# A change to a kernel

A Trainium2 kernel in raw Bass. Each change is traced through the code before it is run; then its result is given, and at the end why.

## The inputs

The reference program's inputs, by name, type and shape:

~~~text
x: float32 [16, 128, 256]
ctx_1024: float32 [16, 128, 256]
L0_xattn_wq: float32 [256, 256]
L0_xattn_bq: float32 [256]
L0_xattn_wk: float32 [256, 256]
L0_xattn_bk: float32 [256]
L0_xattn_wv: float32 [256, 256]
L0_xattn_bv: float32 [256]
L0_ffn_Wg: float32 [256, 8]
L0_ffn_bg: float32 [8]
L0_ffn_W1: float32 [8, 256, 1024]
L0_ffn_b1: float32 [8, 1024]
L0_ffn_W2: float32 [8, 1024, 256]
L0_ffn_b2: float32 [8, 256]
~~~

## The kernel

This version passes the check below. Parts that the changes do not touch are left out, as marked.

~~~python
from contextlib import ExitStack
import concourse.bass as bass
from concourse import mybir
P = 128
ALU = mybir.AluOpType
ACT = mybir.ActivationFunctionType
AX_X = mybir.AxisListType.X
F32 = mybir.dt.float32
F16 = mybir.dt.float16
BF16 = mybir.dt.bfloat16
I32 = mybir.dt.int32
def build_xattn_moe(nc, x, ctx_in, wq, bq, wk, bk, wv, bv, wg, bg, w1, b1, w2, b2, out):
    NB, S, D = x.shape
    NE, _, F = w1.shape
    HEADS = 16
    HD = D // HEADS
    DC = D // P
# ... lines 18 to 22 left out
    U = 4
    NU = NB // U
    N = NB * S
    TPE = N // P
    ITEM = 2 * P
    ROW = D + NE
    SKIP = 2 * N
    SCALE = 1.0 / HD ** 0.5
    TOPK = 2
    assert S == P and NU >= 2 and NE == 8
    x_v = x.rearrange("b s d -> s b d")
    out_v = out
    out_rows = out.rearrange("b s d -> (b s) d")
    w1_v = w1.rearrange("e (c p) f -> e p c f", p=P)
    w2_v = w2.rearrange("e (c p) d -> e p c d", p=P)
    table = nc.dram_tensor("token_table", [N, ROW], F32).ap()
    table_v = table.rearrange("(b s) d -> b s d", s=S)
    with ExitStack() as stack:
        def sb(name, shape, dt=F32):
            return stack.enter_context(nc.sbuf_tensor(name, shape, dt))
        def sem(name):
            return stack.enter_context(nc.semaphore(name))
        ident = sb("ident", [P, P])
        head_mask = sb("head_mask", [P, HC])
        earlier = sb("earlier", [P, P], BF16)
        ones_bf = sb("ones_bf", [P, P], BF16)
# ... lines 49 to 51 left out
        iota_i = sb("iota_i", [P, P], I32)
        codes_i = sb("codes_i", [P, U, NE], I32)
        tok_i = sb("tok_i", [P, NB], I32)
        tok1 = sb("tok1", [P, NB])
        minus_half = sb("minus_half", [P, NB])
        wq_sb = sb("wq_sb", [P, DC, D])
        wk_sb = sb("wk_sb", [P, DC, D])
        wv_sb = sb("wv_sb", [P, DC, D])
        wg_sb = sb("wg_sb", [P, DC, NE])
        bv_bc = sb("bv_bc", [P, D])
        bg_bc = sb("bg_bc", [P, NE])
        b2_bc = sb("b2_bc", [P, NE, D])
# ... lines 64 to 66 left out
        x_all = sb("x_all", [P, NB, D])
        ctx_sb = sb("ctx_sb", [P, D])
# ... lines 69 to 73 left out
        xn = sb("xn", [P, D])
        xcT = sb("xcT", [P, 2 * DC, P])
# ... lines 76 to 83 left out
        att = sb("att", [P, D])
        x1 = sb("x1", [P, D])
        stats2 = sb("stats2", [P, 6])
        mv2 = sb("mv2", [P, 2])
        vare2 = sb("vare2", [P, 1])
        rstd2 = sb("rstd2", [P, 1])
# ... lines 90 to 95 stand in the diff
        eq = sb("eq", [P, U, NE])
        t4 = sb("t4", [P, 4, U])
# ... lines 98 to 103 stand in the diff
        picked = sb("picked", [P, U, NE], BF16)
        before = sb("before", [P, U, NE], BF16)
        run = sb("run", [P, NE], BF16)
        rank = sb("rank", [P, TOPK, U])
        rank_i = sb("rank_i", [P, TOPK, U], I32)
        tile_i = sb("tile_i", [P, TOPK, U], I32)
        slot_i = sb("slot_i", [P, TOPK, U], I32)
        slot_f = sb("slot_f", [P, TOPK, U])
        col_f = sb("col_f", [P, TOPK, U])
        hot_s = sb("hot_s", [P, TOPK * U, P], F16)
        hot_c = sb("hot_c", [P, TOPK * U, P], F16)
        ids = sb("ids", [P, NE * TPE])
        ids_f = sb("ids_f", [P, NE * TPE])
        ids_get = sb("ids_get", [P, NE * TPE], I32)
        ids_put = sb("ids_put", [P, NE * TPE], I32)
        cnt_f = sb("cnt_f", [P, NE])
        cnt_i = sb("cnt_i", [P, NE], I32)
        items = sb("items", [P, NE], I32)
# ... lines 122 to 127 stand in the diff
        rows1 = sb("rows1", [P, ROW])
        rows = [rows0, rows1]
        cw_next = sb("cw_next", [P, 2, NE])
        cw_now = sb("cw_now", [P, 2, NE])
        xT = sb("xT", [P, DC, ITEM])
        hT = sb("hT", [P, FC, ITEM])
        yb = sb("yb", [P, 2, D])
        yw0 = sb("yw0", [P, D])
        yw1 = sb("yw1", [P, D])
# ... lines 137 to 142 stand in the diff
        small_in = sem("bias_rows_loaded")
        bcast_in = sem("broadcast_biases_loaded")
        consts = sem("constants_built")
        pool_step = sem("pool_step")
        bias_ps = sem("biases_transposed")
# ... lines 148 to 151 left out
        xcT_ps = sem("xcT_in_psum")
        xcT_sb = sem("xcT_in_sbuf")
# ... lines 154 to 174 left out
        xn2T_sb = sem("xn2T_in_sbuf")
        lg_ps = sem("logits_in_psum")
        lg_read = sem("logits_read")
        lg_s = sem("logits_shifted")
        ex_s = sem("router_exp_done")
# ... lines 180 to 185 stand in the diff
        ids_s = sem("ids_added")
        run_s = sem("totals_done")
        cnt_ps = sem("counts_in_psum")
        lists = sem("lists_ready")
        w_in = [sem("ffn_weights0_loaded"), sem("ffn_weights1_loaded")]
# ... lines 191 to 193 left out
        xt_sb = sem("item_in_sbuf")
        h_ps = sem("hidden_in_psum")
        h_sb = sem("hidden_in_sbuf")
        y_ps = sem("y_in_psum")
        y_b = sem("y_biased")
# ... lines 199 to 205 stand in the diff
            if not isinstance(value, int):
                if eng.engine not in wait_registers:
                    wait_registers[eng.engine] = eng.alloc_register(f"wait_value_{len(wait_registers)}")
                eng.reg_mov(wait_registers[eng.engine], value)
                value = wait_registers[eng.engine]
            eng.wait_ge(consts, 1)
            eng.wait_ge(signal, value)
        def groups(eng, body):
            body(0, False)
            with eng.Fori(1, NU - 1) as q:
                body(q, False)
            body(NU - 1, True)
        @block.sync
        def _(sp):
            sp.dma_start(x_all[:, 0:U, :], x_v[:, 0:U, :]).then_inc(x_in[0], 16)
            sp.dma_start(ctx_sb[:], ctx_in[0]).then_inc(ctx_s, 16)
            sp.dma_start(x_all[:, U:, :], x_v[:, U:, :]).then_inc(x_in[1], 16)
# ... lines 223 to 228 stand in the diff
                    sp.wait_ge(x1_s, b + 1)
                    sp.dma_start(out_v[bass.ds(b, 1)].rearrange("o s d -> (o s) d"), x1[:]).then_inc(x1_out, 16)
                    sp.wait_ge(xn2_s, b + 1)
                    sp.dma_start(table_v[bass.ds(b, 1), :, 0:D].rearrange("o s d -> (o s) d"),
                                 xn2[:]).then_inc(xn2_out, 16)
                    if not (last and u >= U - 3):
# ... lines 235 to 244 stand in the diff
            sp.wait_ge(lists, 1)
            done = sp.alloc_register("sp_items_done")
            sp.reg_mov(done, 0)
            with sp.Fori(0, NE // 2 - 1) as pair:
                for par in range(2):
                    n = sp.value_load(items[0:1, bass.ds(pair * 2 + par, 1)], min_val=1, max_val=N // ITEM)
                    sp.reg_add(done, done, n)
                    sp.wait_ge(y_ps, sp.snap(done))
                    e = pair * 2 + (par + 2)
                    sp.dma_start(w1_sb[par][:], w1_v[bass.ds(e, 1)].rearrange("o p c f -> (o p) c f")
                                 ).then_inc(w_in[par], 16)
                    sp.dma_start(w2_sb[par][:], w2_v[bass.ds(e, 1)].rearrange("o p c d -> (o p) c d")
                                 ).then_inc(w_in[par], 16)
            for par in range(2):
# ... lines 259 to 267 stand in the diff
                pe.wait_ge(ctx_s, (b + 1) * 16)
                if isinstance(b, int) and b == 0:
                    pass
                else:
                    pe.wait_ge(v_sb, b)
                for j in range(2 * DC):
                    src = xn if j < DC else ctx_sb
                    m = pe.transpose(ps[:, MB, j * P:(j + 1) * P], src[:, (j % DC) * P:(j % DC + 1) * P], ident[:])
                m.then_inc(xcT_ps, 1)
                pe.wait_ge(xcT_sb, b + 1)
                if isinstance(b, int) and b == 0:
                    pe.wait_ge(wts_in, 64)
                for j in range(2 * DC):
                    w = wq_sb if j < DC else wk_sb
                    src = 0 if j < DC else DC
                    for c in range(DC):
                        m = pe.matmul(ps[:, OB, j * P:(j + 1) * P], w[:, c, (j % DC) * P:(j % DC + 1) * P],
                                      xcT[:, src + c, :], start=(c == 0), stop=(c == DC - 1))
                m.then_inc(qk_ps, 1)
                for c in range(DC):
                    m = pe.matmul(ps[:, MB, 0:D], xcT[:, DC + c, :], wv_sb[:, c, :],
                                  start=(c == 0), stop=(c == DC - 1))
                m.then_inc(v_ps, 1)
            def scores(b):
                pe.wait_ge(qk_sb, b + 1)
                for c in range(DC):
                    pe.wait_ge(kmask_s, b * DC + c + 1)
                    for g in range(HC // GH):
                        m = pe.matmul(ps[:, c * (HC // GH) + g, :], qkT[:, c, :],
                                      kmask[:, c, g * GH:(g + 1) * GH, :], start=True, stop=True)
                    m.then_inc(s_ps, 1)
            def turn_probs(b, g):
# ... lines 300 to 302 left out
                elif g == 1 and not (isinstance(b, int) and b == 0):
                    pe.wait_ge(lg_read, b)
                for i in range(GH):
                    m = pe.transpose(ps[:, PT + g % 2, i * P:(i + 1) * P], probs[:, g * GH + i, :], ident[:])
                m.then_inc(pT_ps, 1)
            def times_v(b, g, more1):
                pe.wait_ge(pT_act if g % 2 else pT_dve, b * (NG // 2) + g // 2 + 1)
                if g == 0:
                    pe.wait_ge(v_sb, b + 1)
                    if more1:
                        pe.wait_ge(qk_sb, b + 2)
                for i in range(GH):
                    m = pe.matmul(ps[i * VW:(i + 1) * VW, OB, g * P:(g + 1) * P],
# ... lines 316 to 318 left out
            def body(q, last):
                for u in range(U):
                    b = q * U + u
                    more1 = not (last and u >= U - 1)
                    more2 = not (last and u >= U - 2)
                    turn_probs(b, 0)
                    turn_probs(b, 1)
                    for g in range(NG):
                        times_v(b, g, more1)
                        if g + 2 < NG:
                            turn_probs(b, g + 2)
                    if more1:
                        scores(b + 1)
                    pe.wait_ge(o_sb, b + 1)
                    for g in range(NG):
# ... lines 334 to 339 stand in the diff
                        m = pe.transpose(ps[:, PT + 1, c * P:(c + 1) * P], xn2[:, c * P:(c + 1) * P], ident[:])
                    m.then_inc(xn2T_ps, 1)
                    pe.wait_ge(xn2T_sb, b + 1)
                    for c in range(DC):
# ... lines 344 to 360 stand in the diff
            prep(0)
# ... lines 362 to 367 stand in the diff
            pe.reg_mov(g, 1)
            chunks = pe.alloc_register("pe_chunks")
            pe.reg_mov(chunks, 0)
            def turn_item(k):
                pe.wait_ge(gat, k * 32)
                pe.wait_ge(xt_sb, k)
                for half in range(2):
                    for c in range(DC):
                        m = pe.transpose(ps[:, OB, c * ITEM + half * P:c * ITEM + (half + 1) * P],
                                         rows[half][:, c * P:(c + 1) * P], ident[:])
# ... lines 378 to 380 left out
            with pe.Fori(0, NE // 2) as pair:
                for par in range(2):
                    n = pe.value_load(items[0:1, bass.ds(pair * 2 + par, 1)], min_val=1, max_val=N // ITEM)
                    wait_alone(pe, w_in[par], pair * 32 + 32)
                    with pe.Fori(0, n) as _i:
                        k = pe.snap(g)
                        hc = pe.snap(chunks)
                        pe.wait_ge(xt_sb, k + 1)
                        for f in range(FC):
                            if f >= 4:
                                pe.wait_ge(h_sb, hc + f - 3)
                            for c in range(DC):
                                m = pe.matmul(ps[:, f % 4, 0:ITEM], w1_sb[par][:, c, f * P:(f + 1) * P],
# ... lines 394 to 400 stand in the diff
                                m = pe.matmul(ps[:, PT + half, 0:D], hT[:, f, half * P:(half + 1) * P],
                                              w2_sb[par][:, f, :], start=(f == 0), stop=(f == FC - 1))
                        m.then_inc(y_ps, 1)
                        pe.reg_add(g, g, 1)
                        pe.reg_add(chunks, chunks, FC)
        @block.scalar
        def _(act):
# ... lines 408 to 413 left out
            act.dma_start(wg_sb[:], wg.rearrange("(c p) n -> p c n", p=P)).then_inc(wts_in, 16)
            act.dma_start(bv_bc[:], bv.partition_broadcast(P)).then_inc(bcast_in, 16)
            act.dma_start(bg_bc[:], bg.partition_broadcast(P)).then_inc(bcast_in, 16)
            act.dma_start(b2_bc[:], b2.partition_broadcast(P)).then_inc(bcast_in, 16)
# ... lines 418 to 425 stand in the diff
                                           bias=negmax[:, h:h + 1])
                        if h % GH == GH - 1:
                            m.then_inc(exp_s, 1)
            def body(q, last):
                for u in range(U):
                    b = q * U + u
                    for g in (1, 3):
                        act.wait_ge(pT_ps, b * NG + g + 1)
                        if g == 3:
                            act.wait_ge(pv_s, b * NG + 2)
                        act.copy(pT[:, 1, :, :], ps[:, PT + 1, :].rearrange("p (i n) -> p i n", i=GH)
                                 ).then_inc(pT_act, 1)
# ... lines 438 to 450 stand in the diff
            with act.Fori(0, NE) as e:
                n = act.value_load(items[0:1, bass.ds(e, 1)], min_val=1, max_val=N // ITEM)
                with act.Fori(0, n) as _i:
                    k = act.snap(g)
                    for f in range(FC):
                        act.wait_ge(h_ps, k + f + 1)
                        act.activation(hT[:, f, :], ps[:, f % 4, 0:ITEM], ACT.Gelu_apprx_tanh,
                                       bias=bias_cols[:, bass.ds(e * FC + f, 1)]).then_inc(h_sb, 1)
# ... lines 459 to 465 stand in the diff
                step[0] += 1
                m.then_inc(dve_step, 1)
            def settle(own=False):
                if own:
                    wait_alone(dve, dve_step, base[0] + step[0])
                else:
                    dve.wait_ge(dve_step, base[0] + step[0])
            def ln1_stats(q):
                for u in range(U):
                    did(dve.bn_stats(stats[:, u, :],
                                     x_all[:, bass.ds(q * U + u, 1), :].rearrange("p o d -> p (o d)")))
# ... lines 477 to 480 left out
                did(dve.tensor_copy(mean[:, bass.ds(q * U, U)], mv[:, :, 0:1].rearrange("p b o -> p (b o)")))
                dve.tensor_scalar(vare[:, bass.ds(q * U, U)], mv[:, :, 1:2].rearrange("p b o -> p (b o)"),
                                  1e-5, None, ALU.add).then_inc(stats_done, 1)
            def normalise(b, q):
                dve.wait_ge(rstd_done, q + 1)
                if isinstance(b, int) and b == 0:
                    pass
                else:
                    dve.wait_ge(xcT_ps, b)
# ... lines 490 to 498 stand in the diff
                    dve.wait_ge(s_ps, b * DC)
                    dve.wait_ge(kmask_s, b * DC)
                dve.tensor_tensor(qkT[:], ps[:, OB, :].rearrange("p (j n) -> p j n", j=2 * DC),
                                  bias_cols[:, NE * FC:NBR].unsqueeze(2).to_broadcast([P, 2 * DC, P]),
                                  ALU.add).then_inc(qk_sb, 1)
            def copy_v(b):
                dve.wait_ge(v_ps, b + 1)
                if not (isinstance(b, int) and b == 0):
                    dve.wait_ge(pv_s, b * NG)
                dve.tensor_tensor(v_ext[:, :, 0:HD], ps[:, MB, 0:D].rearrange("p (h n) -> p h n", h=HEADS),
                                  bv_bc[:].rearrange("p (h n) -> p h n", h=HEADS), ALU.add).then_inc(v_sb, 1)
            def row_max(b, c):
                dve.wait_ge(s_ps, b * DC + c + 1)
                if c == 0 and not (isinstance(b, int) and b == 0):
                    dve.wait_ge(exp_s, b * NG)
                nb = HC // GH
                dve.tensor_reduce(negmax[:, c * HC:(c + 1) * HC],
                                  ps[:, c * nb:(c + 1) * nb, :].rearrange("p g (h n) -> p (g h) n", h=GH),
# ... lines 517 to 523 stand in the diff
                for u in range(U):
                    b = q * U + u
                    more1 = not (last and u >= U - 1)
                    more2 = not (last and u >= U - 2)
                    if more2:
                        normalise(b + 2, q if u < U - 2 else q + 1)
                    for g in (0, 2):
                        dve.wait_ge(pT_ps, b * NG + g + 1)
                        if g == 2:
# ... lines 533 to 541 stand in the diff
                    settle()
                    did(dve.tensor_tensor(att[:].rearrange("p (h n) -> p h n", h=HEADS), o_v[:, :, 0:HD],
                                          inv_sum[:].unsqueeze(2).to_broadcast([P, HEADS, HD]), ALU.mult))
                    settle()
                    if not (isinstance(q, int) and q == 0 and u == 0):
                        dve.wait_ge(x1_out, b * 16)
                    dve.tensor_tensor(x1[:], att[:], x_all[:, bass.ds(b, 1), :].rearrange("p o d -> p (o d)"),
                                      ALU.add).then_inc(x1_s, 1)
                    dve.wait_ge(x1_s, b + 1)
                    did(dve.bn_stats(stats2[:], x1[:]))
                    settle(own=True)
# ... lines 553 to 578 stand in the diff
                did(dve.reciprocal(t4[:, 2, :], t4[:, 1, :]))
                settle()
                did(dve.tensor_tensor(pr[:], ex[:], bc(t4[:, 2, :]), ALU.mult))
                settle()
                src = pr
                for k in range(TOPK):
                    did(dve.tensor_reduce(top[:, k, :], src[:], AX_X, ALU.max))
                    settle()
                    did(dve.tensor_tensor(eq[:], src[:], bc(top[:, k, :]), ALU.is_equal))
                    settle()
                    did(dve.tensor_tensor(eq[:], eq[:], codes[:], ALU.mult))
                    settle()
                    did(dve.tensor_reduce(code[:, k, :], eq[:], AX_X, ALU.max))
                    settle()
                    did(dve.tensor_tensor(onehot[:, k], codes[:], bc(code[:, k, :]), ALU.is_equal))
                    settle()
                    if k == 0:
                        did(dve.scalar_tensor_tensor(pr2[:], onehot[:, 0], -2.0, pr[:], ALU.mult, ALU.add))
                        settle()
                        src = pr2
                if not (isinstance(q, int) and q == 0):
                    dve.wait_ge(rank_ps, q)
                did(dve.tensor_tensor(picked[:], onehot[:, 0], onehot[:, 1], ALU.add))
                did(dve.tensor_copy(before[:, 0, :], run[:]))
                settle()
                for u in range(1, U):
# ... lines 605 to 610 stand in the diff
                settle()
                did(dve.reciprocal(t4[:, 2, :], t4[:, 3, :]))
                settle()
                did(dve.tensor_tensor(wtop[:], top[:], t4[:, 2:3, :].to_broadcast([P, TOPK, U]), ALU.mult))
                settle()
                did(dve.tensor_tensor(ohw[:].rearrange("p k u e -> p (k u) e"),
                                      onehot[:].rearrange("p k u e -> p (k u) e"),
                                      wtop[:].rearrange("p k u -> p (k u)").unsqueeze(2).to_broadcast([P, TOPK * U, NE]),
                                      ALU.mult))
                settle()
# ... lines 621 to 633 stand in the diff
                did(dve.tensor_scalar(tile_i[:], rank_i[:], 7, None, ALU.arith_shift_right))
                did(dve.tensor_scalar(slot_i[:], rank_i[:], P - 1, None, ALU.bitwise_and))
                settle()
                did(dve.tensor_copy(slot_f[:], slot_i[:]))
                did(dve.scalar_tensor_tensor(col_f[:], code[:], -float(TPE), tile_i[:], ALU.mult, ALU.add))
                settle()
                for k in range(TOPK):
                    for u in range(U):
                        dve.tensor_scalar(hot_s[:, k * U + u, :], iota_s[:], slot_f[:, k, u:u + 1], None, ALU.is_equal)
# ... lines 643 to 650 stand in the diff
            settle()
            did(dve.memset(v_ext[:, :, HD:HD + 1], 1.0))
            dve.wait_ge(x_in[0], 16)
            ln1_stats(0)
            dve.wait_ge(bias_ps, 1)
            did(dve.tensor_copy(bias_cols[:], ps[:, PT, 0:NBR]))
            dve.wait_ge(bcast_in, 48)
# ... lines 658 to 670 stand in the diff
            def counted(q, last):
# ... lines 672 to 679 stand in the diff
            dve.wait_ge(cnt_ps, 1)
            dve.wait_ge(run_s, 1)
            did(dve.tensor_scalar(cnt_f[:], ps[:, PT + 1, 0:NE], float(ITEM - 1), None, ALU.add))
            settle()
            did(dve.tensor_copy(cnt_i[:], cnt_f[:]))
            settle()
            did(dve.tensor_scalar(cnt_i[:], cnt_i[:], ITEM.bit_length() - 1, None, ALU.arith_shift_right))
            settle()
            did(dve.tensor_scalar(items[:], cnt_i[:], 1.0, None, ALU.max))
            did(dve.tensor_scalar(ids_get[:], ids[:], -1.0, 0.0, ALU.add, ALU.max))
# ... lines 690 to 698 stand in the diff
            dve.reg_mov(g, 1)
            def take_item(k):
                dve.wait_ge(xt_ps, k)
                for half in range(2):
                    dve.tensor_copy(cw_next[:, half, :], rows[half][:, D:ROW])
# ... lines 704 to 710 stand in the diff
                n = dve.value_load(items[0:1, bass.ds(e, 1)], min_val=1, max_val=N // ITEM)
# ... lines 712 to 718 stand in the diff
                    dve.wait_ge(y_ps, k)
                    for half in range(2):
                        m = dve.tensor_tensor(yb[:, half, :], ps[:, PT + half, 0:D],
# ... lines 722 to 728 stand in the diff
                    m.then_inc(y_s, 1)
                    dve.reg_add(g, g, 1)
        @block.gpsimd
        def _(pool):
            n = [0]
            def did(m):
                n[0] += 1
                m.then_inc(pool_step, 1)
            def settle():
                pool.wait_ge(pool_step, n[0])
            did(pool.memset(ident[:], 0.0))
            did(pool.memset(head_mask[:], SCALE))
            did(pool.memset(ones_bf[:], 1.0))
            did(pool.memset(minus_half[:], -0.5))
            did(pool.iota(iota_i[:], pattern=[[1, P]], base=0, channel_multiplier=0))
            did(pool.iota(codes_i[:], pattern=[[0, U], [-1, NE]], base=NE, channel_multiplier=0))
            did(pool.iota(tok_i[:], pattern=[[P, NB]], base=1, channel_multiplier=1))
            settle()
            did(pool.affine_select(out=ident[:], in_=ident[:], compare_op=ALU.not_equal, fill=1.0, base=0,
                                   pattern=[[-1, P]], channel_multiplier=1))
            did(pool.affine_select(out=earlier[:], in_=ones_bf[:], compare_op=ALU.is_gt, fill=0.0, base=0,
                                   pattern=[[1, P]], channel_multiplier=-1))
            did(pool.affine_select(out=head_mask[:], in_=head_mask[:], compare_op=ALU.is_ge, fill=0.0, base=0,
                                   pattern=[[-HD, HC]], channel_multiplier=1))
            did(pool.tensor_copy(iota_s[:], iota_i[:]))
            did(pool.tensor_copy(codes[:], codes_i[:]))
            did(pool.tensor_copy(tok1[:], tok_i[:]))
            settle()
            did(pool.tensor_scalar(iota_c[:], iota_s[:], -float(NE * TPE), None, ALU.add))
# ... lines 758 to 764 stand in the diff
                                   ).then_inc(rstd_done, 1)
            def mask_keys(b):
                pool.wait_ge(qk_sb, b + 1)
                for c in range(DC):
                    pool.tensor_tensor(kmask[:, c, :, :], qkT[:, DC + c:DC + c + 1, :].to_broadcast([P, HC, P]),
                                       head_mask[:].unsqueeze(2).to_broadcast([P, HC, P]), ALU.mult
                                       ).then_inc(kmask_s, 1)
            def body(q, last):
                if not last:
                    ln1_rstd(q + 1)
                for u in range(U):
                    b = q * U + u
                    pool.wait_ge(var2_s, b + 1)
                    pool.tensor_tensor(rstd2[:], vare2[:], minus_half[:, 0:1], ALU.pow).then_inc(rstd2_s, 1)
# ... lines 779 to 794 stand in the diff
                for half in range(2):
# ... lines 796 to 810 stand in the diff
                    k = pool.snap(g)
                    col = e * TPE + i * 2
                    wait_alone(pool, xt_sb, k)
# ... lines 814 to 828 stand in the diff
def kernel(**inputs):
    import numpy as _np
    import concourse.bacc as _bacc
    from concourse import mybir as _mybir
# ... lines 833 to 844 left out
~~~

## The check

Each version is built for the chip and then run in the instruction-level simulator with its race detector on. The run must end, and the outputs must be finite and agree with the reference within bounds. A version can fail by a data race, a semaphore race, a deadlock, NaN or inf, wrong values, a read of memory that it has not written, or a refusal by the build. The simulator fills memory that was never written with NaN and refuses most reads of bytes that still belong to an earlier tile.

## Change 1, to the kernel above

~~~diff
--- before.py
+++ after.py
@@ -90,6 +90,7 @@
         xn2 = sb("xn2", [P, D])
         xn2T = sb("xn2T", [P, DC, P])
         lg = sb("lg", [P, U, NE])
+        lgs = sb("lgs", [P, U, NE])
         ex = sb("ex", [P, U, NE])
         pr = sb("pr", [P, U, NE])
         pr2 = sb("pr2", [P, U, NE])
@@ -98,6 +99,7 @@
         top = sb("top", [P, TOPK, U])
         code = sb("code", [P, TOPK, U])
         onehot = sb("onehot", [P, TOPK, U, NE])
+        ohr = sb("ohr", [P, TOPK, U, NE])
         ohw = sb("ohw", [P, TOPK, U, NE])
         wtop = sb("wtop", [P, TOPK, U])
         cw = sb("cw", [P, U, NE])
@@ -122,6 +124,7 @@
         w1_sb = [sb(f"w1_sb{i}", [P, DC, F]) for i in range(2)]
         w2_sb = [sb(f"w2_sb{i}", [P, FC, D]) for i in range(2)]
         get_idx = sb("get_idx", [P, 2], I32)
+        put_new = sb("put_new", [P, 2], I32)
         put_next = sb("put_next", [P, 2], I32)
         put_idx = sb("put_idx", [P, 2], I32)
         rows0 = sb("rows0", [P, ROW])
@@ -137,6 +140,7 @@
         yw = [yw0, yw1]
         ps = stack.enter_context(nc.psum_tensor("ps", [P, 8, 512], F32))
         PT, OB, MB = 4, 6, 7
+        RK = D
         x_in = [sem("x_in_first"), sem("x_in_rest")]
         ctx_s = sem("ctx_loaded")
         wts_in = sem("attn_weights_loaded")
@@ -180,6 +184,7 @@
         cw_s = sem("combine_weights_done")
         cw_out = sem("combine_weights_stored")
         pick_s = sem("choices_done")
+        rank_read = sem("ranks_read")
         rank_ps = sem("ranks_in_psum")
         hot_s_done = sem("onehots_done")
         ids_ps = sem("ids_in_psum")
@@ -199,7 +204,7 @@
         y_s = sem("y_scaled")
         cw_moved = sem("cw_moved")
         put_s = sem("rows_added")
-        pstep2 = sem("pool_step2")
+        put_q = sem("put_queue_moved")
         block = stack.enter_context(nc.Block())
         wait_registers = {}
         def wait_alone(eng, signal, value):
@@ -223,6 +228,10 @@
             for b in range(2):
                 sp.wait_ge(xcT_ps, b + 1)
                 sp.dma_start(ctx_sb[:], ctx_in[b + 1]).then_inc(ctx_s, 16)
+            def store_cw(q):
+                sp.wait_ge(cw_s, q + 1)
+                sp.dma_start(table_v[bass.ds(q * U, U), :, D:ROW].rearrange("b s e -> s b e"),
+                             cw[:]).then_inc(cw_out, 16)
             def body(q, last):
                 for u in range(U):
                     b = q * U + u
@@ -235,10 +244,10 @@
                         sp.wait_ge(xcT_ps, b + 3)
                         sp.dma_start(ctx_sb[:], ctx_in[bass.ds(b + 3, 1)].rearrange("o s d -> (o s) d")
                                      ).then_inc(ctx_s, 16)
-                sp.wait_ge(cw_s, q + 1)
-                sp.dma_start(table_v[bass.ds(q * U, U), :, D:ROW].rearrange("b s e -> s b e"),
-                             cw[:]).then_inc(cw_out, 16)
+                    if u == 3 and not (isinstance(q, int) and q == 0):
+                        store_cw(q - 1)
             groups(sp, body)
+            store_cw(NU - 1)
             sp.wait_ge(x1_out, NB * 16)
             sp.wait_ge(xn2_out, NB * 16)
             sp.wait_ge(cw_out, NU * 16)
@@ -259,9 +268,21 @@
                 n = sp.value_load(items[0:1, NE - 2 + par:NE - 1 + par], min_val=1, max_val=N // ITEM)
                 sp.reg_add(done, done, n)
             total = sp.snap(done)
-            wait_alone(sp, put_s, (total + 1) * 32)
+            wait_alone(sp, put_s, (total + 3) * 32)
         @block.tensor
         def _(pe):
+            def rank_group(q):
+                pe.wait_ge(pick_s, q + 1)
+                rk = ps[:, MB, RK:RK + U * NE]
+                pe.matmul(rk, earlier[:], picked[:].rearrange("p u e -> p (u e)"), start=True, stop=False)
+                pe.matmul(rk, ones_bf[:], before[:].rearrange("p u e -> p (u e)"), start=False, stop=True
+                          ).then_inc(rank_ps, 1)
+            def place_ids(q):
+                pe.wait_ge(hot_s_done, q + 1)
+                for k in range(TOPK * U):
+                    m = pe.matmul(ps[:, MB, 384:512], hot_s[:, k, :], hot_c[:, k, :],
+                                  start=(k == 0), stop=(k == TOPK * U - 1))
+                m.then_inc(ids_ps, 1)
             def prep(b):
                 pe.wait_ge(consts, 1)
                 pe.wait_ge(xn_done, b + 1)
@@ -334,6 +355,10 @@
                         m = pe.transpose(ps[:, PT, g * P:(g + 1) * P], oT_sb[:, g, :], ident[:])
                     m.then_inc(o_ps, 1)
                     if more2:
+                        if u == 2 and not (isinstance(q, int) and q == 0):
+                            pe.wait_ge(rank_read, q)
+                        if u == 3 and not (isinstance(q, int) and q == 0):
+                            pe.wait_ge(ids_s, q)
                         prep(b + 2)
                     pe.wait_ge(xn2_s, b + 1)
                     for c in range(DC):
@@ -344,17 +369,10 @@
                         m = pe.matmul(ps[:, PT + 1, D + u * NE:D + (u + 1) * NE], xn2T[:, c, :], wg_sb[:, c, :],
                                       start=(c == 0), stop=(c == DC - 1))
                     m.then_inc(lg_ps, 1)
-                pe.wait_ge(pick_s, q + 1)
-                rk = ps[:, PT + 1, 320:320 + U * NE]
-                pe.matmul(rk, earlier[:], picked[:].rearrange("p u e -> p (u e)"), start=True, stop=False)
-                pe.matmul(rk, ones_bf[:], before[:].rearrange("p u e -> p (u e)"), start=False, stop=True
-                          ).then_inc(rank_ps, 1)
-                pe.wait_ge(hot_s_done, q + 1)
-                for k in range(TOPK * U):
-                    m = pe.matmul(ps[:, PT + 1, 384:512], hot_s[:, k, :], hot_c[:, k, :],
-                                  start=(k == 0), stop=(k == TOPK * U - 1))
-                m.then_inc(ids_ps, 1)
-                wait_alone(pe, ids_s, q + 1)
+                    if u == 1 and not (isinstance(q, int) and q == 0):
+                        rank_group(q - 1)
+                    if u == 2 and not (isinstance(q, int) and q == 0):
+                        place_ids(q - 1)
             pe.wait_ge(consts, 1)
             pe.wait_ge(small_in, 48)
             pe.transpose(ps[:, PT, 0:NBR], bias_rows[:], ident[0:NBR, 0:NBR]).then_inc(bias_ps, 1)
@@ -362,6 +380,8 @@
             scores(0)
             prep(1)
             groups(pe, body)
+            rank_group(NU - 1)
+            place_ids(NU - 1)
             pe.wait_ge(run_s, 1)
             pe.matmul(ps[:, PT + 1, 0:NE], ones_bf[:], run[:], start=True, stop=True).then_inc(cnt_ps, 1)
             g = pe.alloc_register("pe_item")
@@ -394,7 +414,7 @@
                                               xT[:, c, :], start=(c == 0), stop=(c == DC - 1))
                             m.then_inc(h_ps, 1)
                         turn_item(k + 1)
-                        pe.wait_ge(y_s, k)
+                        pe.wait_ge(y_s, k + 1)
                         for f in range(FC):
                             pe.wait_ge(h_sb, hc + f + 1)
                             for half in range(2):
@@ -418,8 +438,14 @@
             for par in range(2):
                 act.dma_start(w1_sb[par][:], w1_v[par]).then_inc(w_in[par], 16)
                 act.dma_start(w2_sb[par][:], w2_v[par]).then_inc(w_in[par], 16)
-            def exp_probs(b):
-                for c in range(DC):
+            def copy_xcT(b):
+                act.wait_ge(xcT_ps, b + 1)
+                act.copy(xcT[:], ps[:, MB, :].rearrange("p (j n) -> p j n", j=2 * DC)).then_inc(xcT_sb, 1)
+            def router_exp(q):
+                act.wait_ge(lg_s, q + 1)
+                act.activation(ex[:], lgs[:], ACT.Exp).then_inc(ex_s, 1)
+            def exp_probs(b, chunks=range(DC)):
+                for c in chunks:
                     act.wait_ge(max_s, b * DC + c + 1)
                     for h in range(c * HC, (c + 1) * HC):
                         m = act.activation(probs[:, h, :], ps[:, h // GH, (h % GH) * P:(h % GH + 1) * P], ACT.Exp,
@@ -438,13 +464,20 @@
                     act.wait_ge(pv_s, (b + 1) * NG)
                     act.copy(oT_sb[:], ps[:, OB, :].rearrange("p (g n) -> p g n", g=NG)).then_inc(o_sb, 1)
                     if not (last and u >= U - 1):
-                        exp_probs(b + 1)
+                        exp_probs(b + 1, [0])
+                    if not (last and u >= U - 2):
+                        copy_xcT(b + 2)
+                    if not (last and u >= U - 1):
+                        exp_probs(b + 1, range(1, DC))
                     act.wait_ge(xn2T_ps, b + 1)
                     act.copy(xn2T[:], ps[:, PT + 1, 0:D].rearrange("p (c n) -> p c n", c=DC)).then_inc(xn2T_sb, 1)
-                act.wait_ge(lg_s, q + 1)
-                act.activation(ex[:], lg[:], ACT.Exp).then_inc(ex_s, 1)
+                    if u == 0 and not (isinstance(q, int) and q == 0):
+                        router_exp(q - 1)
+            copy_xcT(0)
             exp_probs(0)
+            copy_xcT(1)
             groups(act, body)
+            router_exp(NU - 1)
             g = act.alloc_register("act_chunks")
             act.reg_mov(g, 0)
             act.wait_ge(lists, 1)
@@ -459,7 +492,7 @@
                     act.reg_add(g, g, FC)
         @block.vector
         def _(dve):
-            PER_GROUP = 2 * U + 1 + 4 * U + 33
+            PER_GROUP = 2 * U + 1 + 4 * U + 31
             step = [0]
             base = [0]
             def did(m):
@@ -490,9 +523,6 @@
                 dve.tensor_scalar(xn[:], x_all[:, bass.ds(b, 1), :].rearrange("p o d -> p (o d)"),
                                   mean[:, bass.ds(b, 1)], rstd[:, bass.ds(b, 1)],
                                   ALU.subtract, ALU.mult).then_inc(xn_done, 1)
-            def copy_xcT(b):
-                dve.wait_ge(xcT_ps, b + 1)
-                dve.tensor_copy(xcT[:], ps[:, MB, :].rearrange("p (j n) -> p j n", j=2 * DC)).then_inc(xcT_sb, 1)
             def copy_qk(b):
                 dve.wait_ge(qk_ps, b + 1)
                 if not (isinstance(b, int) and b == 0):
@@ -517,7 +547,7 @@
                                   AX_X, ALU.max, negate=True).then_inc(max_s, 1)
             def body(q, last):
                 step[0] = 0
-                base[0] = first_steps + q * PER_GROUP
+                base[0] = first_steps + (q * PER_GROUP if isinstance(q, int) and q == 0 else q * PER_GROUP - 31)
                 if not last:
                     dve.wait_ge(x_in[1], 16)
                     ln1_stats(q + 1)
@@ -533,9 +563,12 @@
                             dve.wait_ge(pv_s, b * NG + 1)
                         dve.tensor_copy(pT[:, 0, :, :], ps[:, PT, :].rearrange("p (i n) -> p i n", i=GH)
                                         ).then_inc(pT_dve, 1)
+                    if not (isinstance(q, int) and q == 0):
+                        (no_route, no_route, route_ranks, route_add)[u](q - 1)
                     if more1:
                         copy_v(b + 1)
-                        row_max(b + 1, 0)
+                        for c in range(DC):
+                            row_max(b + 1, c)
                     dve.wait_ge(o_ps, b + 1)
                     o_v = ps[:, PT, :].rearrange("p (h w) -> p h w", w=VW)
                     did(dve.reciprocal(inv_sum[:], o_v[:, :, HD:HD + 1].rearrange("p h o -> p (h o)")))
@@ -553,26 +586,28 @@
                     did(dve.bn_aggr(mv2[:], stats2[:]))
                     settle()
                     dve.tensor_scalar(vare2[:], mv2[:, 1:2], 1e-5, None, ALU.add).then_inc(var2_s, 1)
-                    if more1:
-                        row_max(b + 1, 1)
                     dve.wait_ge(rstd2_s, b + 1)
                     if not (isinstance(q, int) and q == 0 and u == 0):
                         dve.wait_ge(xn2_out, b * 16)
                     dve.tensor_scalar(xn2[:], x1[:], mv2[:, 0:1], rstd2[:], ALU.subtract, ALU.mult).then_inc(xn2_s, 1)
                     if more2:
-                        copy_xcT(b + 2)
                         copy_qk(b + 2)
+                    if not (isinstance(q, int) and q == 0):
+                        (route_softmax, route_choose, route_place, no_route)[u](q - 1)
                     dve.wait_ge(lg_ps, b + 1)
                     dve.tensor_tensor(lg[:, u, :], ps[:, PT + 1, D + u * NE:D + (u + 1) * NE], bg_bc[:], ALU.add
                                       ).then_inc(lg_read, 1)
-                route(q)
             def bc(ap):
                 return ap.unsqueeze(2).to_broadcast([P, U, NE])
-            def route(q):
+            def no_route(q):
+                pass
+            def route_softmax(q):
                 dve.wait_ge(lg_read, (q + 1) * U)
                 did(dve.tensor_reduce(t4[:, 0, :], lg[:], AX_X, ALU.max))
                 settle()
-                dve.tensor_tensor(lg[:], lg[:], bc(t4[:, 0, :]), ALU.subtract).then_inc(lg_s, 1)
+                dve.tensor_tensor(lgs[:], lg[:], bc(t4[:, 0, :]), ALU.subtract).then_inc(lg_s, 1)
+                dve.wait_ge(lg_s, q + 1)
+            def route_choose(q):
                 dve.wait_ge(ex_s, q + 1)
                 did(dve.tensor_reduce(t4[:, 1, :], ex[:], AX_X, ALU.add))
                 settle()
@@ -605,6 +640,14 @@
                     did(dve.tensor_tensor(before[:, u, :], before[:, u - 1, :], picked[:, u - 1, :], ALU.add))
                     settle()
                 dve.tensor_tensor(run[:], before[:, U - 1, :], picked[:, U - 1, :], ALU.add).then_inc(pick_s, 1)
+            def route_ranks(q):
+                dve.wait_ge(rank_ps, q + 1)
+                rk = ps[:, MB, RK:RK + U * NE].rearrange("p (u e) -> p u e", u=U)
+                for k in range(TOPK):
+                    m = dve.tensor_tensor(ohr[:, k], onehot[:, k], rk, ALU.mult)
+                m.then_inc(rank_read, 1)
+                dve.wait_ge(rank_read, q + 1)
+            def route_place(q):
                 did(dve.tensor_tensor(t4[:, 3, :], top[:, 0, :], top[:, 1, :], ALU.add))
                 settle()
                 did(dve.tensor_scalar(t4[:, 3, :], t4[:, 3, :], 1e-8, None, ALU.add))
@@ -621,13 +664,7 @@
                 if not (isinstance(q, int) and q == 0):
                     dve.wait_ge(cw_out, q * 16)
                 dve.tensor_tensor(cw[:], ohw[:, 0], ohw[:, 1], ALU.add).then_inc(cw_s, 1)
-                dve.wait_ge(rank_ps, q + 1)
-                rk = ps[:, PT + 1, 320:320 + U * NE].rearrange("p (u e) -> p u e", u=U)
-                dve.wait_ge(cw_s, q + 1)
-                for k in range(TOPK):
-                    did(dve.tensor_tensor(ohw[:, k], onehot[:, k], rk, ALU.mult))
-                settle()
-                did(dve.tensor_reduce(rank[:], ohw[:], AX_X, ALU.add))
+                did(dve.tensor_reduce(rank[:], ohr[:], AX_X, ALU.add))
                 settle()
                 did(dve.tensor_copy(rank_i[:], rank[:]))
                 settle()
@@ -643,8 +680,9 @@
                         m = dve.tensor_scalar(hot_c[:, k * U + u, :], iota_c[:], col_f[:, k, u:u + 1],
                                               tok1[:, bass.ds(q * U + u, 1)], ALU.is_equal, ALU.mult)
                 m.then_inc(hot_s_done, 1)
+            def route_add(q):
                 dve.wait_ge(ids_ps, q + 1)
-                dve.tensor_tensor(ids[:], ids[:], ps[:, PT + 1, 384:512], ALU.add).then_inc(ids_s, 1)
+                dve.tensor_tensor(ids[:], ids[:], ps[:, MB, 384:512], ALU.add).then_inc(ids_s, 1)
             did(dve.memset(v_ext[:], 0.0))
             did(dve.memset(ids[:], 0.0))
             did(dve.memset(run[:], 0.0))
@@ -658,13 +696,11 @@
             dve.wait_ge(consts, 1)
             settle()
             normalise(0, 0)
-            copy_xcT(0)
             copy_qk(0)
             copy_v(0)
             normalise(1, 0)
             for c in range(DC):
                 row_max(0, c)
-            copy_xcT(1)
             copy_qk(1)
             first_steps = step[0]
             counts = []
@@ -672,8 +708,9 @@
                 body(q, last)
                 counts.append(step[0])
             groups(dve, counted)
-            assert counts[0] == PER_GROUP, counts
-            step_end = base[0] + step[0]
+            assert counts[1] == PER_GROUP, counts
+            for part in (route_softmax, route_choose, route_ranks, route_place, route_add):
+                part(NU - 1)
             dve.wait_ge(ids_s, NU)
             dve.wait_ge(pick_s, NU)
             dve.tensor_copy(cnt_f[:], run[:]).then_inc(run_s, 1)
@@ -690,9 +727,6 @@
             did(dve.tensor_scalar(ids_f[:], ids[:], 0.0, float(SKIP), ALU.is_equal, ALU.mult))
             settle()
             did(dve.scalar_tensor_tensor(ids_put[:], ids[:], -1.0, ids_f[:], ALU.add, ALU.add))
-            settle()
-            for half in range(2):
-                did(dve.memset(yw[half][:], 0.0))
             settle()
             dve.memset(cw_now[:], 0.0).then_inc(lists, 1)
             g = dve.alloc_register("dve_item")
@@ -704,7 +738,7 @@
                 dve.tensor_copy(xT[:], ps[:, OB, :].rearrange("p (c n) -> p c n", c=DC)).then_inc(xt_sb, 1)
             dve.wait_ge(lists, 1)
             dve.memset(cw_next[:], 0.0).then_inc(xt_sb, 1)
-            dve.memset(cw_now[:], 0.0).then_inc(y_s, 1)
+            dve.memset(cw_now[:], 0.0).then_inc(y_s, 2)
             dve.wait_ge(xt_sb, 1)
             take_item(1)
             with dve.Fori(0, NE) as e:
@@ -712,7 +746,7 @@
                 with dve.Fori(0, n) as _i:
                     k = dve.snap(g)
                     dve.wait_ge(xt_sb, k + 1)
-                    dve.wait_ge(y_s, k)
+                    dve.wait_ge(y_s, k + 1)
                     dve.tensor_copy(cw_now[:], cw_next[:]).then_inc(cw_moved, 1)
                     dve.wait_ge(cw_moved, k)
                     take_item(k + 1)
@@ -722,7 +756,7 @@
                                               b2_bc[:, bass.ds(e, 1), :].rearrange("p o d -> p (o d)"), ALU.add)
                     m.then_inc(y_b, 1)
                     dve.wait_ge(y_b, k)
-                    dve.wait_ge(put_s, k * 32)
+                    dve.wait_ge(put_s, (k + 2) * 32)
                     for half in range(2):
                         m = dve.tensor_scalar(yw[half][:], yb[:, half, :],
                                               cw_now[:, half, bass.ds(e, 1)], None, ALU.mult)
@@ -758,7 +792,7 @@
             did(pool.affine_select(out=head_mask[:], in_=head_mask[:], compare_op=ALU.is_ge, fill=0.0, base=HD - 1,
                                    pattern=[[HD, HC]], channel_multiplier=-1))
             settle()
-            pool.memset(put_next[:], SKIP).then_inc(consts, 1)
+            pool.memset(yw[0][:], 0.0).then_inc(consts, 1)
             def ln1_rstd(q):
                 pool.wait_ge(stats_done, q + 1)
                 pool.tensor_tensor(rstd[:, bass.ds(q * U, U)], vare[:, bass.ds(q * U, U)], minus_half[:, 0:U], ALU.pow
@@ -779,16 +813,27 @@
                     if not (last and u >= U - 2):
                         pool.wait_ge(s_ps, (b + 2) * DC)
                         mask_keys(b + 2)
+            def add_rows():
+                for half in range(2):
+                    pool.indirect_dma_start(out_rows, bass.IndirectOffsetOnAxis(put_idx[:, half:half + 1], 0),
+                                            yw[half][:], None, bounds_check=N - 1, oob_is_err=False,
+                                            compute_op=ALU.add).then_inc(put_s, 16)
+            for rows_of in (put_idx, put_next, put_new):
+                pool.memset(rows_of[:], SKIP).then_inc(put_q, 1)
+            pool.memset(yw[1][:], 0.0).then_inc(pool_step, 1)
             ln1_rstd(0)
             mask_keys(0)
             pool.wait_ge(s_ps, DC)
             mask_keys(1)
+            pool.wait_ge(put_q, 3)
+            pool.wait_ge(pool_step, n[0] + 1)
+            pool.wait_ge(consts, 1)
+            add_rows()
             groups(pool, body)
             pool.wait_ge(lists, 1)
             pool.wait_ge(xn2_out, NB * 16)
             pool.wait_ge(cw_out, NU * 16)
             pool.wait_ge(x1_out, NB * 16)
-            pool.memset(put_next[:], SKIP).then_inc(pstep2, 2)
             g = pool.alloc_register("pool_item")
             pool.reg_mov(g, 1)
             def get_rows():
@@ -796,15 +841,16 @@
                     pool.indirect_dma_start(rows[half][:], None, table,
                                             bass.IndirectOffsetOnAxis(get_idx[:, half:half + 1], 0)
                                             ).then_inc(gat, 16)
-            def put_rows(k):
-                wait_alone(pool, pstep2, k * 4 - 2)
-                pool.tensor_copy(put_idx[:], put_next[:]).then_inc(pstep2, 1)
-                wait_alone(pool, pstep2, k * 4 - 1)
+            def put_rows(k, col):
+                wait_alone(pool, put_s, k * 32)
+                wait_alone(pool, put_q, k * 3)
+                pool.tensor_copy(put_idx[:], put_next[:]).then_inc(put_q, 1)
+                wait_alone(pool, put_q, k * 3 + 1)
+                pool.tensor_copy(put_next[:], put_new[:]).then_inc(put_q, 1)
+                wait_alone(pool, put_q, k * 3 + 2)
+                pool.tensor_copy(put_new[:], ids_put[:, bass.ds(col, 2)]).then_inc(put_q, 1)
                 wait_alone(pool, y_s, k)
-                for half in range(2):
-                    pool.indirect_dma_start(out_rows, bass.IndirectOffsetOnAxis(put_idx[:, half:half + 1], 0),
-                                            yw[half][:], None, bounds_check=N - 1, oob_is_err=False,
-                                            compute_op=ALU.add).then_inc(put_s, 16)
+                add_rows()
             with pool.Fori(0, NE) as e:
                 m = pool.value_load(items[0:1, bass.ds(e, 1)], min_val=1, max_val=N // ITEM)
                 with pool.Fori(0, m) as i:
@@ -814,15 +860,13 @@
                     pool.tensor_copy(get_idx[:], ids_get[:, bass.ds(col, 2)]).then_inc(idx_s, 1)
                     wait_alone(pool, idx_s, k)
                     get_rows()
-                    put_rows(k)
-                    pool.tensor_copy(put_next[:], ids_put[:, bass.ds(col, 2)]).then_inc(pstep2, 3)
-                    wait_alone(pool, put_s, k * 32)
+                    put_rows(k, col)
                     pool.reg_add(g, g, 1)
             k = pool.snap(g)
             wait_alone(pool, xt_sb, k)
             get_rows()
-            put_rows(k)
-            wait_alone(pool, put_s, k * 32)
+            put_rows(k, 0)
+            put_rows(k + 1, 0)
             wait_alone(pool, gat, k * 32)
 _INS = ["x", "ctx_1024", "L0_xattn_wq", "L0_xattn_bq", "L0_xattn_wk", "L0_xattn_bk", "L0_xattn_wv", "L0_xattn_bv",
         "L0_ffn_Wg", "L0_ffn_bg", "L0_ffn_W1", "L0_ffn_b1", "L0_ffn_W2", "L0_ffn_b2"]
~~~

### Trace

1. Hunks in diff order.
- New SBUF: `lgs`, `ohr`, `put_new`. New names: `RK = D`, `rank_read`, `put_q`; `pstep2` goes.
- SP: `store_cw(q-1)` moves to u==3 of the next group, with one call after the loop; the final wait is `(total + 3) * 32`.
- PE: `rank_group` and `place_ids` move to u==1 and u==2 of the next group and write bank MB=7 (256:288, 384:512). `prep` gains `rank_read` and `ids_s` waits. The item loop waits `y_s, k + 1`.
- ACT: takes over `copy_xcT`, splits `exp_probs`, and defers `router_exp`.
- DVE: route is split into five parts, the constant becomes 31, `base` shifts by -31, `row_max` chunk 1 moves earlier, yw memsets go, y_s starts at 2, and the yw write waits `(k + 2) * 32`.
- Pool: yw is zeroed here, one `add_rows()` is issued before the groups, and the put queue has three stages.

2. Sizes. The four 128-column transposes of `prep` fill MB's 512 columns, so DC=2 and D=256. `RK` is 256, and ranks end at 288, below 384. Everything fits one 2 KiB bank. SBUF grows by 128+256+8 bytes per partition, which is small.

3. Does `rank_group(q-1)` at PE u=1 hit a live MB access? `prep(b+2)` in that block has waited `xcT_sb`, so ACT's read is over. It left v(b+2) in 0:256. DVE reads that in `copy_v` of block b+1, after `route_ranks` waited `rank_ps`. The start flag clears bits over the bank and not data, as the Trainium skill's PSUM page states; the v group is already complete, so its values stand.

4. Are ranks read before being overwritten? PE's next MB write is `prep` at u=2, behind `pe.wait_ge(rank_read, q)`. In group 1 that needs 1, which `route_ranks(0)` gives in DVE's u=2 before `copy_v`, with no need of that prep. In the last group u=2 has no prep; `place_ids(NU-2)` waits `hot_s_done`, raised by DVE after both the rank read and `copy_v`.

5. Ids: written at PE u=2, read by `route_add` at DVE u=3 before `copy_v`. PE's u=3 prep waits `ids_s, q`. The last group skips that wait, but the next MB write is `rank_group(NU-1)` behind `pick_s` NU, which DVE raises after `route_add(NU-2)`.

6. Does `route_add(NU-1)` read `ids` before `route_add(NU-2)` landed? No `ids_s` wait is direct there. Between them stand many `did`/`settle` pairs on the same strict FIFO queue, and settled later instructions cover the earlier one, the same form as `y_b`, which is raised by half 1 only while both halves are read.

7. `dve_step` count. Softmax has 1. Choose has 3, then 5+5+1, then 2, then 3: 19. Place has 5 up to `ohw`, then rank, rank_i, tile, slot, slot_f, col_f: 11. The total is 31. Body 0 runs no route, so it ends at PER_GROUP-31; group 1 starts at first_steps+PER_GROUP-31. That matches `base`, and `counts[1]` is a full group. The last group omits `ln1_stats`, but only its own starting base matters, and the tail continues `step`.

8. DVE hazards. `lg[:, 0]` of group q is written after `route_softmax(q-1)` waited `lg_s`. `lgs` is rewritten only after `route_choose` waited `ex_s`. `ohr` is read after `rank_read, q+1`. `picked` waits `rank_ps, q`; `hot_s` is rewritten after `ids_ps` was waited for in `route_add`. The removed `cw_s` wait protected `ohw` from the rank product, which now goes to `ohr`.

9. Cycles. ACT in block b: `exp_probs(b+1, [0])` needs max_s, which DVE now supplies before its `o_ps` wait, after PE's `scores(b+1)`. `copy_xcT(b+2)` needs PE's prep, which needs `v_sb` b+2 from the earlier `copy_v(b+1)`. Nothing in that prep needs chunk 1 of exp. At start-up ACT runs copy 0, exp 0, copy 1; `scores(0)` precedes `prep(1)` on PE, and DVE's row_max(0) needs neither copy 1 nor qk 1. `route_choose` at DVE u=1 needs `router_exp`, placed at ACT's u=0 end, whose `lg_s` comes from DVE u=0.

10. Banks 0 to 3: both row_max chunks follow `exp_s` of the old block. ACT's chunk 0 reads banks 0 and 1 while DVE reads 2 and 3. Bank 5 keeps its `lg_read` wait.

11. SP: `store_cw(q-1)` waits `cw_s` q, raised at DVE u=2. `route_place(q-1)` waits `cw_out` (q-1)*16, from the store at u==3 of the preceding group. One store is in flight at a time; the tail adds store NU.

12. Put queue. All three index tiles start at SKIP=2N, and `put_q` is 3. Trip 1 issues SKIP, trip 2 SKIP, trip 3 item 1 with `y_s >= 3`; y_s starts at 2 and item 1 makes it 3. Middle trip k sends item k-2. The tail calls T+1 and T+2 send T-1 and T. Pairs total 1+T+2 = T+3, as SP waits.

13. DVE item k overwrites yw after `(k + 2) * 32`, meaning puts through k+1, the last of which sent item k-1. Put k+1 needs y_s k+1, item k-1 finished, so there is no cycle; for item T the tail's put T+1 serves. `put_rows(k)` first waits `put_s, k * 32`, so one pair is in flight and `put_idx` is not overwritten under a DMA. PE's and DVE's `y_s, k+1` again mean item k-1.

14. First reads: yw[0] is covered by `consts`, yw[1] by `pool_step, n[0] + 1`, the indices by `put_q, 3`. `consts` still follows the final `settle()`, so other engines see all constants.

15. Does the early `add_rows()` race with SP's x1 stores to `out`? Every index is 2N with `bounds_check=N - 1, oob_is_err=False`, so no row is touched. A detector marking the whole of `out` could object; yet each ordinary call issues two scatters to `out_rows` unordered between themselves. Real adds start at trip 3, after `pool.wait_ge(x1_out, NB * 16)`. How the detector treats a skipped index is not shown.

16. Weighing: no cycle, miscount or unordered bytes were found. The riskiest new access is the early scatter, closed by SKIP exceeding the bound. Next is the shared bank 7, closed by `pe.wait_ge(rank_read, q)` and `pe.wait_ge(ids_s, q)`. The forecast is a pass.

Verdict before the run: it passes the check (chance of passing: 77 in 100).

### Result

The version passed the check.

## Why change 1 passed

A near version deadlocked:

~~~text
DeadlockException: Deadlock detected!
simulate(): machine quiescent with 9 timeline(s) still parked — deadlock:
  Core 0: DVE waits for PE, PE waits for DVE.
  The program has branches, so an instruction said to be still to come may never run.
  Core 0: DVE is stuck at I-2808 (RegisterAlu, just before kernel.py:530): qk_in_psum (Sem115) is 8 and must be >= 9. PE I-788 (Matmult, kernel.py:304) adds 1 on each pass of its loop, and PE is stuck in that loop at I-976; 5 more instructions would add to it.
[cut]
~~~

From that version to this one (the hunks that bear on the fault; 8 others are left out):

~~~diff
--- before.py
+++ after.py
@@ -563,4 +564,6 @@
                         dve.tensor_copy(pT[:, 0, :, :], ps[:, PT, :].rearrange("p (i n) -> p i n", i=GH)
                                         ).then_inc(pT_dve, 1)
+                    if not (isinstance(q, int) and q == 0):
+                        (no_route, no_route, route_ranks, route_add)[u](q - 1)
                     if more1:
                         copy_v(b + 1)
@@ -591,5 +594,5 @@
                         copy_qk(b + 2)
                     if not (isinstance(q, int) and q == 0):
-                        [route_softmax, route_choose, route_place, route_add][u](q - 1)
+                        (route_softmax, route_choose, route_place, no_route)[u](q - 1)
                     dve.wait_ge(lg_ps, b + 1)
                     dve.tensor_tensor(lg[:, u, :], ps[:, PT + 1, D + u * NE:D + (u + 1) * NE], bg_bc[:], ALU.add
@@ -636,4 +641,11 @@
                     settle()
                 dve.tensor_tensor(run[:], before[:, U - 1, :], picked[:, U - 1, :], ALU.add).then_inc(pick_s, 1)
+            def route_ranks(q):
+                dve.wait_ge(rank_ps, q + 1)
+                rk = ps[:, MB, RK:RK + U * NE].rearrange("p (u e) -> p u e", u=U)
+                for k in range(TOPK):
+                    m = dve.tensor_tensor(ohr[:, k], onehot[:, k], rk, ALU.mult)
+                m.then_inc(rank_read, 1)
+                dve.wait_ge(rank_read, q + 1)
             def route_place(q):
                 did(dve.tensor_tensor(t4[:, 3, :], top[:, 0, :], top[:, 1, :], ALU.add))
@@ -653,12 +665,5 @@
                     dve.wait_ge(cw_out, q * 16)
                 dve.tensor_tensor(cw[:], ohw[:, 0], ohw[:, 1], ALU.add).then_inc(cw_s, 1)
-                dve.wait_ge(rank_ps, q + 1)
-                rk = ps[:, MB, RK:RK + U * NE].rearrange("p (u e) -> p u e", u=U)
-                dve.wait_ge(cw_s, q + 1)
-                for k in range(TOPK):
-                    m = dve.tensor_tensor(ohw[:, k], onehot[:, k], rk, ALU.mult)
-                m.then_inc(rank_read, 1)
-                dve.wait_ge(rank_read, q + 1)
-                did(dve.tensor_reduce(rank[:], ohw[:], AX_X, ALU.add))
+                did(dve.tensor_reduce(rank[:], ohr[:], AX_X, ALU.add))
                 settle()
                 did(dve.tensor_copy(rank_i[:], rank[:]))
~~~

The easiest place to break was PE's `prep(b + 2)` at u=2 and u=3, which now sits behind `pe.wait_ge(rank_read, q)` and `pe.wait_ge(ids_s, q)`. DVE needs that prep's `qk_ps` for `copy_qk(b + 2)`. So DVE must raise both semaphores before `copy_qk`. The line `(no_route, no_route, route_ranks, route_add)[u](q - 1)`, placed ahead of `copy_v` and `copy_qk`, does this.

The near version read the ranks inside `route_place`, and called `route_place` and `route_add` after `copy_qk(b + 2)`. Its message has DVE needing qk_in_psum >= 9 with 8 present. `copy_qk(b + 2)` waits b + 3, so b = 6: q = 1, u = 2. Preps 0 to 7 gave the 8. The cut report does not name PE's wait at I-976; it is likely `rank_read` >= 1, whose increment stood behind DVE's blocked wait. By the code, `ids_s` at u=3 had the same cycle (not run).

The product now goes to `ohr`, so the early read does not depend on `ohw`. `rank_group(q - 1)` is issued at PE's u=1, before the guarded prep, so `route_ranks` needs nothing from it. The deciding rule comes from the code's waits and program order; the message confirms the cycle.

The trace in hindsight. The forecast was right. Step 4 decided it: `route_ranks(0)` raises `rank_read` to 1 in DVE's u=2 "before `copy_v`, with no need of that prep"; step 5 does the same for `ids_s`. Neither names `copy_qk`, the wait on which the near version hung, but the order they state covers it. The recounts hold: 1 + 19 + 11 = 31 steps, and 1 + T + 2 = T + 3 put pairs. The pass settles step 15's doubt for the simulator's detector only: the early SKIP scatter beside the x1 stores was accepted. It says nothing about the chip. Steps 3 to 5 and 9 touch prep and value loops with some lines left out, but the deciding waits are printed.

To carry over. When a producer's next write is newly guarded by a "has been read" semaphore, check that the consuming engine raises it before its own first wait on what that guarded block produces, in the first group where the guard is active.
